# A change to a kernel

A Trainium2 kernel in raw Bass. Each change is traced through the code before it is run; then its result is given, and at the end why.

## The inputs

From the reference program:

~~~python
kernel_name = 'mk_decoder_postln_d1_seqx_r4_7a6ce6'
~~~

The reference program's inputs, by name, type and shape:

~~~text
x: float32 [4, 512, 256]
ctx_1024: float32 [4, 512, 256]
L0_attn_Wq: float32 [256, 256]
L0_attn_bq: float32 [256]
L0_attn_Wk: float32 [256, 256]
L0_attn_bk: float32 [256]
L0_attn_Wv: float32 [256, 256]
L0_attn_bv: float32 [256]
L0_attn_Wo: float32 [256, 256]
L0_attn_bo: float32 [256]
L0_xattn_Wq: float32 [256, 256]
L0_xattn_bq: float32 [256]
L0_xattn_Wk: float32 [256, 256]
L0_xattn_bk: float32 [256]
L0_xattn_Wv: float32 [256, 256]
L0_xattn_bv: float32 [256]
L0_xattn_Wo: float32 [256, 256]
L0_xattn_bo: float32 [256]
L0_ffn_gate_w: float32 [256, 8]
L0_ffn_gate_b: float32 [8]
L0_ffn_w1: float32 [8, 256, 1024]
L0_ffn_b1: float32 [8, 1024]
L0_ffn_w2: float32 [8, 1024, 256]
L0_ffn_b2: float32 [8, 256]
L0_ffn_ws1: float32 [256, 1024]
L0_ffn_bs1: float32 [1024]
L0_ffn_ws2: float32 [1024, 256]
L0_ffn_bs2: float32 [256]
~~~

## The kernel

This version passes the check below. Parts that the changes do not touch are left out, as marked.

~~~python
from contextlib import ExitStack
import concourse.bass as bass
from concourse import mybir
F = mybir.dt.float32
FR = mybir.dt.float32r
I32 = mybir.dt.int32
ACT = mybir.ActivationFunctionType
ALU = mybir.AluOpType
AX = mybir.AxisListType.X
AXY = mybir.AxisListType.XY
P = 128
B, S, D = 4, 512, 256
T = B * S
NT = S // P
KD = D // P
E, HID = 8, 1024
NH = HID // P
HEADS, DH = 16, 16
HALF = HEADS // 2
PT_BANK = (0, 1, 4, 5)
QK_BANK = (6, 4, 7, 5)
UNITS = 16
SCALE1 = 1.0 / 16.0
SCALE2 = 0.25
NEG = -3.0e38
EPS = 1e-5
TILES = (2 * T + (P - 1) * E) // P
LOOPS = (TILES - 4) // 2
REST = 2 + 2 * LOOPS
SLOTS = TILES * P
CT = 2 * P
CHUNKS = T // CT
EARLY = 4
WARM = 24
WARM_B = 16
WARM_G = 5
WARM_E = 20
ROW = D + 2
# ... lines 39 to 44 stand in the diff
    return [n for n in (i - 1, i + 1) if 0 <= n < NT]
def build(nc, x_d, xT_d, cT_d, w_d, brow_d, bcol_d, gate_w_d, gate_b_d,
          w1_d, b1T_d, w2_d, b2_d, ws1_d, bs1T_d, ws2_d, bs2_d, out_d):
    ctx = ExitStack()
    with ctx:
        def sb(name, shape, dt=F, stack=ctx):
            return stack.enter_context(nc.sbuf_tensor(name, shape, dt))
# ... lines 52 to 58 stand in the diff
        ident = sb("ident", [P, P])
        zero = sb("zero", [P, 1, 1])
        causal = sb("causal", [P, P])
        brow = sb("brow", [P, 3, D])
        bcol = sb("bcol", [P, 5, KD])
        logits = sb("logits", [P, B * NT, E])
        half_pow = sb("half_pow", [P, NT])
        stats = sb("stats", [P, NT, 6])
        mv = sb("mv", [P, 2, NT, 2])
        rstd = sb("rstd", [P, 2, NT])
        var_eps = sb("var_eps", [P, 2, NT])
        gate_w = sb("gate_w", [P, KD, E])
        gate_b = sb("gate_b", [P, 1])
        pad_no = sb("pad_no", [P, TILES], I32)
        pad_end = sb("pad_end", [P, TILES, 2])
        att = ExitStack()
        W_s = [sb("w1_s", [P, 4, 2, KD, D], FR, att)]
        q_stack = sb("q_stack", [P, HEADS, S], FR, att)
        W_s.append(sb("w2_s", [P, 4, 2, KD, D], FR, att))
        k_stack = sb("k_stack", [P, HEADS // 2, S], FR, att)
        a_s = sb("a_s", [P, 2, KD, S], FR, att)
        c_s = sb("c_s", [P, 2, KD, S], FR, att)
        q_s = sb("q_s", [P, KD, 2, S], FR, att)
        k_s = sb("k_s", [P, KD, 2, S], FR, att)
# ... lines 83 to 89 stand in the diff
        x_raw = sb("x_raw", [P, KD, S], F, att)
        c_raw = sb("c_raw", [P, KD, S], F, att)
        v_wait = c_raw[:, :, :].rearrange("p k t -> p (k t)").rearrange("p (n d) -> p n d", n=NT)
        res = sb("res", [P, 2, NT, D], F, att)
        v_aug = sb("v_aug", [P, NT, HEADS, 32], F, att)
        pT = sb("pT", [P, 2, 2, 768], F, att)
        probs = pT[:, :, :, :].rearrange("p a b c -> p (a b c)")[:, 0:NT * S].rearrange(
            "p (n k) -> p n k", n=NT)
        pT_flat = pT[:, :, :, :].rearrange("p a b c -> p (a b c)")
        x2T = pT_flat[:, 0:KD * S].rearrange("p (k t) -> p k t", k=KD)
        lgT = pT_flat[:, KD * S:KD * S + P]
        raw2 = v_aug[:, :, :, :].rearrange("p a b c -> p (a b c)").rearrange(
            "p (w k n) -> p w k n", w=4, k=KD)
        attn = sb("attn", [P, NT, D], F, att)
        mx = sb("mx", [P, NT, HALF, 3], F, att)
        ncross = sb("ncross", [P, NT, HALF], F, att)
        dloc = sb("dloc", [P, 2, NT, HALF], F, att)
        wloc = sb("wloc", [P, NT, HALF], F, att)
        cw = sb("cw", [P, 4, NT, HALF], F, att)
        cmb = sb("cmb", [P, NT, HALF, DH], F, att)
        nmax = sb("nmax", [P, NT], F, att)
        den = sb("den", [P, 2, NT], F, att)
        turned = ExitStack()
        oT = sb("oT", [P, 2, 2, S], F, turned)
        oT_flat = oT[:, :, :, :].rearrange("p a b c -> p (a b c)")
        raw1 = oT_flat[:, 0:4 * KD * D].rearrange("p (w k n) -> p w k n", w=4, k=KD)
        turned.close()
        q1_s = sb("q1_s", [P, 2, KD, S], FR, att)
        att.close()
        EW = 2 * KD * HID
        mo = ExitStack()
        ws = sb("ws", [P, EW], F, mo)
# ... lines 122 to 142 left out
        R = {n: sb("r_" + n, [P, B * NT, E], F, mo) for n in
             ("t0", "oh1", "oh2", "lg2", "mask", "c0", "c1", "pos")}
        r1 = {n: sb("r1_" + n, [P, B * NT], F, mo) for n in ("m1", "i1", "m2", "i2", "e2", "g1", "g2", "s1", "s2")}
        cmp = sb("cmp", [P, E, 16], F, mo)
        cmpt = sb("cmpt", [P, TILES, E], F, mo)
        nt_e = sb("nt_e", [P, E], F, mo)
        end_e = sb("end_e", [P, E], F, mo)
        beg_e = sb("beg_e", [P, E], F, mo)
        one_e = sb("one_e", [P, E], F, mo)
        tab_f = sb("tab_f", [P, TILES], F, mo)
        table = sb("table", [P, TILES], I32, mo)
        mo.close()
        sh = ExitStack()
        sb("early", [P, (1 + EARLY) * EW], F, sh)
        ws_s = sb("ws_s", [P, 2, EW], FR, sh)
        h_s = sb("h_s", [P, 2, NH, CT], FR, sh)
        xT_s = sb("xT_s", [P, 2, KD, CT], FR, sh)
        h_full = sb("h_full", [P, NH, CT], F, sh)
        xT_full = sb("xT_full", [P, KD, CT], F, sh)
        sh.close()
        fin = ExitStack()
        sb("kept", [P, EW], F, fin)
        yl = sb("yl", [P, B, NT, 2, D], F, fin)
        stats_f = sb("stats_f", [P, B, NT, 6], F, fin)
        mean_f = sb("mean_f", [P, B, NT, 2], F, fin)
        var_f, rstd_f, bias_f = (sb(n, [P, B, NT], F, fin) for n in ("var_f", "rstd_f", "bias_f"))
        fo = sb("fo", [P, B, NT, D], F, fin)
        fin.close()
        ps = ctx.enter_context(nc.psum_tensor("ps", [P, 8, 512], F))
        names = """x_in w1_in w2_in w1_hi w1_lo wvo_ps bvo_ps bvo bq_set b_in x_raw_in c_raw_in wsplit wsplit_hi consts consts2 masks xbo pad_set pad_out
          xa_hi xa_lo qk1_ps qk1_hi qk1_lo v1_ps v1_hi v1_lo s1_ps s1_max s1_exp p1_den
# ... lines 174 to 180 stand in the diff
          ws_hi ws1_lo ws2_lo sx_out sxT_ps sxT_out sx_hi sx_lo sh_ps sh_out sh_hi sh_lo sy_ps sy_out x_sum
          xT_ps xT_out meta_in h_ps h_out hT_ps hT_out y_ps y_sum y_out y_idx
          f_x f_x0 f_step f_var f_pow f_bias f_out o_sent
          """.split()
# ... lines 185 to 194 stand in the diff
            for n, (a, b) in enumerate(PARTS):
                m = nc.tensor.matmul(out, lhs(a), rhs(b), start=first and n == 0,
                                     stop=last and n == 2, skip_group_check=check)
            return m
        @block.sync
        def _(sp):
            for i in range(4):
                sp.dma_start(raw1[:, i, :, :], w_d[i].rearrange("(k p) n -> p k n", p=P)).then_inc(s["w1_in"], 16)
            sp.dma_start(x_raw[:, :, :], xT_d[:, 0:S].rearrange("(k p) t -> p k t", p=P)).then_inc(s["x_raw_in"], 16)
            sp.dma_start(bcol[:, :, :].rearrange("p i k -> p (i k)"), bcol_d).then_inc(s["b_in"], 16)
            sp.dma_start(brow[:, :, :], brow_d.partition_broadcast(P)).then_inc(s["b_in"], 16)
            sp.dma_start(gate_w[:, :, :], gate_w_d.rearrange("(k p) e -> p k e", p=P)).then_inc(s["b_in"], 16)
            sp.dma_start(gate_b[:, :], gate_b_d.rearrange("(p o) -> p o", o=1)).then_inc(s["b_in"], 16)
            for i in range(4):
                sp.dma_start(raw2[:, i, :, :], w_d[4 + i].rearrange("(k p) n -> p k n", p=P)).then_inc(s["w2_in"], 16)
            for b in range(B):
                sp.dma_start(X[:, NT * b:NT * b + NT, :],
                             x_d[b * S:(b + 1) * S, :].rearrange("(n p) d -> p n d", p=P)).then_inc(s["x_in"], 16)
            sp.dma_start(c_raw[:, :, :], cT_d[:, 0:S].rearrange("(k p) t -> p k t", p=P)).then_inc(s["c_raw_in"], 16)
            sp.wait_ge(s["pad_set"], 4)
# ... lines 215 to 236 stand in the diff
                            for par in range(2):
                                r, at = 32 * sec + 16 * par, HALF + PAIRS * par + g0
                                sp.dma_start(q_stack[r:r + 16, at:at + PAIRS // 2, :].bitcast(F),
                                             q_rows[part].rearrange("(a r g) t -> a r g t", a=2, g=PAIRS)
                                             [par][:, g0:g0 + PAIRS // 2, :]).then_inc(part_done, 16)
            def aug_rows(b, h):
                sp.wait_ge(s["augT_out"], 2 * b + h + 1)
                sp.dma_start(q_stack[96:100, h * HALF:(h + 1) * HALF, :].bitcast(F),
                             augT[:, :].bitcast(F)).then_inc(s["aug_in"], 16)
            def body(b, first, last):
                nb = (b + 1) % B
                if first:
# ... lines 249 to 256 stand in the diff
                    sp.dma_start(x_raw[:, :, :], xT_d[:, bass.ts(nb, S)].rearrange("(k p) t -> p k t", p=P))\
# ... lines 258 to 264 stand in the diff
                                 ws2_d.rearrange("(k p) n -> p k n", p=P)).then_inc(s["ws_in"], 16)
# ... lines 266 to 280 stand in the diff
            body(B - 1, False, True)
            sp.wait_ge(s["lgT_out"], B)
            sp.wait_ge(s["x_kept"], 2 * B)
            sp.wait_ge(s["pad_out"], 32)
            sp.dma_start(b1T[:, 0:NH], bs1T_d).then_inc(s["eb_in"], 16)
            sp.dma_start(b1T[:, NH:], b1T_d).then_inc(s["eb_in"], 16)
            sp.dma_start(b2b[:, 0, :], bs2_d.partition_broadcast(P)).then_inc(s["eb_in"], 16)
            sp.dma_start(b2b[:, 1:, :], b2_d.partition_broadcast(P)).then_inc(s["eb_in"], 16)
            def load_expert(e):
                sp.dma_start(we[:, e, 0:KD * HID].rearrange("p (k n) -> p k n", k=KD),
                             w1_d[e].rearrange("(k p) n -> p k n", p=P)).then_inc(s["we_in"], 16)
                sp.dma_start(we[:, e, KD * HID:].rearrange("p (k n) -> p k n", k=NH),
                             w2_d[e].rearrange("(k p) n -> p k n", p=P)).then_inc(s["we_in"], 16)
            for e in range(EARLY):
                load_expert(e)
            for q in range(2):
                sp.wait_ge(st_sent[q], 16 * 2 * T // P // 2)
            sp.wait_ge(s["sxT_ps"], CHUNKS)
            for q in range(2):
                sp.dma_start(xs[:, q, :], slot_rows[q * P:(q + 1) * P, 0:D]).then_inc(xs_in[q], 16)
            sp.dma_start(meta[:, :, :], slot_rows[:, D:].rearrange("(i p) m -> p i m", p=P)).then_inc(s["meta_in"], 16)
            def rows_ahead(i, q):
                t = 2 * i + q
                sp.wait_ge(s["xT_ps"], t + 1)
                sp.dma_start(xs[:, q, :], slot_rows[bass.ts(t + 2, P), 0:D]).then_inc(xs_in[q], 16)
            sp.wait_ge(s["we_in"], 32 * EARLY)
            sp.wait_ge(s["sy_ps"], CHUNKS)
            for i in range(E - EARLY):
                load_expert(EARLY + i)
# ... lines 310 to 319 left out
            for b in range(B):
                sp.dma_start(yl[:, b, :, :, :],
                             pair_out[2 * b * S:2 * (b + 1) * S, :].rearrange("(n p k) d -> p n k d", p=P, k=2))\
                    .then_inc(yl_in[b], 16)
            for b in range(B):
                sp.wait_ge(s["f_out"], b + 1)
                sp.dma_start(out_d[b * S:(b + 1) * S, :].rearrange("(n p) d -> p n d", p=P),
                             fo[:, b, :, :]).then_inc(s["o_sent"], 16)
            sp.wait_ge(s["o_sent"], 16 * B)
        @block.gpsimd
        def _(pool):
            def split(dst, src, free, hi, lo, n):
                for sem_, value in free:
                    pool.wait_ge(s[sem_], value)
                nc.gpsimd.tensor_tensor(dst[:, 0, :, :], src[:, :, :], zero[:, :, :].broadcast_to([P, KD, S]), ALU.add)\
                    .then_inc(s[hi], 1)
                pool.wait_ge(s[hi], n + 1)
                nc.gpsimd.tensor_tensor(dst[:, 1, :, :], src[:, :, :], dst[:, 0, :, :].bitcast(F), ALU.subtract)\
                    .then_inc(s[lo], 1)
            nc.gpsimd.memset(zero[:, :, :], 0.0).then_inc(s["zeroed"], 1)
            pool.wait_ge(s["zeroed"], 1)
            split(a_s, x_raw, (("x_raw_in", 16),), "xa_hi", "xa_lo", 0)
            nc.gpsimd.memset(ident[:, :], 0.0).then_inc(s["consts"], 1)
            nc.gpsimd.memset(causal[:, :], 0.0).then_inc(s["consts"], 1)
            nc.gpsimd.memset(half_pow[:, :], -0.5).then_inc(s["consts"], 1)
            pool.wait_ge(s["consts"], 3)
            nc.gpsimd.affine_select(out=ident[:, :], in_=ident[:, :], compare_op=ALU.not_equal, fill=1.0,
                                    base=0, pattern=[[-1, P]], channel_multiplier=1).then_inc(s["consts"], 1)
            nc.gpsimd.affine_select(out=causal[:, :], in_=causal[:, :], compare_op=ALU.is_ge, fill=NEG,
                                    base=0, pattern=[[-1, P]], channel_multiplier=1).then_inc(s["consts"], 1)
            pool.wait_ge(s["consts"], 5)
            nc.gpsimd.tensor_copy(mask_s[:, 0, :], ident[:, :]).then_inc(s["consts"], 1)
# ... lines 352 to 358 stand in the diff
            nc.gpsimd.memset(pad_end[:, :, :], 0.0).then_inc(s["pad_set"], 1)
            nc.gpsimd.iota(pad_no[:, :], pattern=[[P, TILES]], base=2 * T, channel_multiplier=1).then_inc(s["pad_set"], 1)
            pool.wait_ge(s["pad_set"], 3)
            nc.gpsimd.tensor_copy(pad_end[:, :, 0], pad_no[:, :]).then_inc(s["pad_set"], 1)
            pool.wait_ge(s["w2_in"], 16 * 4)
            for i in range(4):
                nc.gpsimd.tensor_copy(W_s[1][:, i, 0, :, :], raw2[:, i, :, :]).then_inc(s["wsplit_hi"], 1)
            for i in range(4):
                pool.wait_ge(s["wsplit_hi"], i + 1)
                nc.gpsimd.tensor_tensor(W_s[1][:, i, 1, :, :], raw2[:, i, :, :],
                                        W_s[1][:, i, 0, :, :].bitcast(F), ALU.subtract).then_inc(s["wsplit"], 1)
            pool.wait_ge(s["b_in"], 64)
            pool.wait_ge(s["x_in"], 16 * B)
            pool.wait_ge(s["bvo"], 1)
            for b in range(B):
                Xb = X[:, NT * b:NT * b + NT, :]
                nc.gpsimd.tensor_tensor(Xb, Xb, brow[:, 0:1, :].broadcast_to([P, NT, D]), ALU.add)\
                    .then_inc(s["xbo"], 1)
            nc.gpsimd.memset(q_stack[:, :, :].bitcast(F), 0.0).then_inc(s["masks"], 1)
            nc.gpsimd.memset(mx[:, :, :, :], -NEG).then_inc(s["masks"], 1)
            pool.wait_ge(s["wsplit"], 4)
            nc.gpsimd.memset(v_aug[:, :, :, :], 0.0).then_inc(s["masks"], 1)
            pool.wait_ge(s["masks"], 3)
            nc.gpsimd.memset(v_aug[:, :, :, DH:DH + 1], 1.0).then_inc(s["masks"], 1)
            def norm_pow(c, slot):
                pool.wait_ge(s["ln_step"], 3 * c + 3)
                nc.gpsimd.tensor_tensor(rstd[:, slot, :], var_eps[:, slot, :], half_pow[:, :], ALU.pow).then_inc(s["ln_pow"], 1)
            def keep_x1(b):
                pool.wait_ge(s["x1_out"], b + 1)
# ... lines 388 to 433 left out
            pool.wait_ge(s["lgT_out"], B)
# ... lines 435 to 508 left out
        def _(act):
            def copy(out, in_, name):
                nc.scalar.activation(out, in_, ACT.Copy).then_inc(s[name], 1)
            def copy_bias(out, in_, bias, name):
                nc.scalar.activation(out, in_, ACT.Identity, bias=bias).then_inc(s[name], 1)
            def aug_rows(a, free):
# ... lines 515 to 517 left out
                copy(augT[:, :], ps[0:4 * HALF, 3, :], "augT_out")
            def glue_and_attention1(g, n, a, free):
# ... lines 520 to 531 left out
                if n is not None:
                    projected(2)
                    projected(3)
                    for j in range(2):
                        act.wait_ge(s["v1_ps"], 2 * n + j + 1)
                        copy(v_s[:, 0, 2 * j:2 * j + 2, :], ps[:, j, :].rearrange("p (n d) -> p n d", n=2), "v1_hi")
                if g is not None:
                    act.wait_ge(s["at_ps"], g + 1)
                    copy(a_s[:, 0, :, :], ps[:, 2:4, :], "at_hi")
# ... lines 541 to 545 left out
                def turned(i):
                    act.wait_ge(s["pt_ps"], NT * n + i + 1)
                    at = i * (i + 1) // 2
                    copy(pT_s[:, 0, at:at + i + 1, :],
# ... lines 550 to 559 left out
            def gate_rows(g, bank):
                act.wait_ge(s["g_ps"], g + 1)
                copy(x2T, ps[:, bank:bank + 2, :], "g_out")
# ... lines 563 to 565 left out
            def project2(b, c, g):
                def projected(j):
                    dst, blk = (k_s, q_s)[j % 2], j // 2
                    act.wait_ge(s["qk2_ps"], 4 * b + j + 1)
                    copy_bias(dst[:, blk, 0, :], ps[:, QK_BANK[j], :], bcol[:, 4 - j % 2, blk:blk + 1], "qk2_hi")
                act.wait_ge(s["x1_ps"], b + 1)
                copy(a_s[:, 0, :, :], ps[:, 4:6, :], "x1_hi")
                if g is not None:
                    gate_rows(g, 0)
                if c is not None:
                    for away in k_away + q_away:
                        act.wait_ge(away, 16 * b)
                projected(0)
                if c is not None:
                    aug_rows(c + 1, True)
                projected(1)
                if c is not None:
                    if g is not None:
                        act.wait_ge(s["cb_out"], c)
                    local_weight(c, 0)
                if g is not None:
                    gate_logits(g, 4)
                projected(2)
                projected(3)
                if c is None:
                    act.wait_ge(s["parity_set"], 1)
                    act.wait_ge(s["masks"], 1)
                for p in (0, 2):
                    act.wait_ge(s["sel_ps"], PAIRS * b + p + 1)
                    for par in range(2):
# ... lines 596 to 601 stand in the diff
                    copy(v_wait[:, 2 * i:2 * i + 2, :], ps[:, 6 + i, :].rearrange("p (n d) -> p n d", n=2), "v2_out")
            def half(a, c):
                if c is not None:
                    for u in range(UNITS):
                        m, i = u // 2, (u // 2) % NT
                        w = 2 * P * len(side_blocks(i))
                        bank = 2 if a is None and u % 2 else 4
                        at = 2 * UNITS * c + 2 * u
                        act.wait_ge(s["b_ps"], at + 1)
                        if m >= 2:
                            act.wait_ge(s["pv_done"], 8 * c + m - 1)
                        nc.scalar.activation(pT[:, m % 2, u % 2, 0:2 * P], ps[:, bank, 256:512], ACT.Exp, scale=SCALE2)\
                            .then_inc(s["b_exp"], 1)
                        act.wait_ge(s["b_ps"], at + 2)
                        nc.scalar.activation(pT[:, m % 2, u % 2, 2 * P:2 * P + w], ps[:, bank + 1, 0:w], ACT.Exp,
                                             scale=SCALE2).then_inc(s["b_exp"], 1)
                        if u == 9:
                            out_local(c, 0)
                    out_local(c, 1)
            def out_local(c, g):
                act.wait_ge(s["pv_done"], 8 * c + 4 * g + 4)
                copy(oT[:, g, 0, :], ps[:, 6, :], "oc_out")
            def local_weight(c, h):
                nc.scalar.activation(wloc[:, :, :], dloc[:, h, :, :], ACT.Exp, scale=-SCALE2).then_inc(s["w_exp"], 1)
            def body(b, first, last):
                half(2 * b, None if first else 2 * b - 1)
                glue_and_attention1(None if first else b - 1, None if last else b + 1, 2 * b, not first)
                half(2 * b + 1, 2 * b)
                if not last:
# ... lines 631 to 651 left out
            def x_turned(c, first=False):
# ... lines 653 to 655 left out
                copy(xT_full[:, :, :], ps[:, 7, :].rearrange("p (k t) -> p k t", k=KD), "sxT_out")
# ... lines 657 to 665 left out
            act.wait_ge(s["lgT_out"], B)
# ... lines 667 to 669 left out
            for i in range(2):
                copy(ws_s[:, 0, i * KD * HID:(i + 1) * KD * HID], ws[:, i * KD * HID:(i + 1) * KD * HID], "ws_hi")
# ... lines 672 to 686 left out
            def expert_tiles(table_expert):
                def x_out(t, q, reused=True):
# ... lines 689 to 691 left out
                    copy(xT[:, q, :, :], ps[:, 7 * q, 0:KD * P].rearrange("p (k t) -> p k t", k=KD), "xT_out")
# ... lines 693 to 731 left out
        def _(dve):
            def lo_of(out, full, hi, name):
                nc.vector.tensor_tensor(out, full, hi.bitcast(F), ALU.subtract).then_inc(s[name], 1)
            def lo_of_bias(out, full, bias, hi, name):
                nc.vector.scalar_tensor_tensor(out=out, in0=full, scalar=bias, in1=hi.bitcast(F),
# ... lines 737 to 739 left out
            qk_hi = W_s[0][:, 0:2, 0, :, :].rearrange("p w k n -> p w (k n)")
            for i, scale in enumerate((SCALE1, 1.0)):
                nc.vector.tensor_scalar(qk_hi[:, i, :], qk[:, i, :], scale, None, ALU.mult).then_inc(s["w1_hi"], 1)
            for i, scale in enumerate((SCALE1, 1.0)):
                dve.wait_ge(s["w1_hi"], i + 1)
                nc.vector.scalar_tensor_tensor(out=W_s[0][:, i, 1, :, :].rearrange("p k n -> p (k n)"), in0=qk[:, i, :],
# ... lines 746 to 750 left out
            vo_hi = W_s[0][:, 2, 0, :, :].rearrange("p k n -> p (k n)")
            nc.vector.tensor_copy(vo_hi, ps[:, 0, :]).then_inc(s["w1_hi"], 1)
            dve.wait_ge(s["w1_hi"], 3)
            lo_of(W_s[0][:, 2, 1, :, :].rearrange("p k n -> p (k n)"), ps[:, 0, :], vo_hi, "w1_lo")
            dve.wait_ge(s["bvo_ps"], 1)
            nc.vector.tensor_tensor(brow[:, 0, :], ps[:, 1, 0:D], brow[:, 0, :], ALU.add).then_inc(s["bvo"], 1)
            nc.vector.memset(k_stack[96:P, :, :].bitcast(F), 1.0).then_inc(s["k_ones"], 1)
            dve.wait_ge(s["consts"], 5)
            nc.vector.tensor_reduce(parity[:, :], ident[:, :].rearrange("p (k a r) -> p a k r", a=2, r=DH), AXY, ALU.max)\
                .then_inc(s["parity_set"], 1)
# ... lines 761 to 764 left out
            def norm_var(c, slot):
                at = 3 * c
                dve.wait_ge(s["ln_step"], at + 1)
# ... lines 768 to 771 left out
                dve.wait_ge(s["ln_step"], at + 2)
# ... lines 773 to 809 left out
            def glue_and_attention1(g, n, kept):
# ... lines 811 to 835 left out
                def turned(i):
                    dve.wait_ge(s["pt_hi"], NT * n + i + 1)
                    at = i * (i + 1) // 2
                    lo_of(pT_s[:, 1, at:at + i + 1, :],
                          ps[:, PT_BANK[i], 0:(i + 1) * P].rearrange("p (j q) -> p j q", q=P),
                          pT_s[:, 0, at:at + i + 1, :], "pt_lo")
# ... lines 842 to 860 left out
                    residual1(n)
            def gates(b, bank):
                dve.wait_ge(s["lgT_ps"], b + 1)
                nc.vector.tensor_copy(logits[:, bass.ts(b, NT), :],
                                      ps[:, bank, P:2 * P].rearrange("p (n e) -> p n e", e=32)[:, :, 0:E]).then_inc(s["lgT_out"], 1)
            def project2(b, g, c):
                def projected(j):
                    t, blk = (k_s, q_s)[j % 2], j // 2
                    dve.wait_ge(s["qk2_hi"], 4 * b + j + 1)
                    lo_of_bias(t[:, blk, 1, :], ps[:, QK_BANK[j], :], bcol[:, 4 - j % 2, blk:blk + 1], t[:, blk, 0, :],
                               "qk2_lo")
                dve.wait_ge(s["x1_hi"], b + 1)
                lo_of(a_s[:, 1, :, :], ps[:, 4:6, :], a_s[:, 0, :, :], "x1_lo")
                projected(0)
                projected(1)
                if c is not None:
                    if g is None:
                        dve.wait_ge(s["pad_out"], 32)
                    combine(c, 0)
                if g is not None:
                    gates(g, 4)
                projected(2)
                projected(3)
                if c is None:
                    dve.wait_ge(s["parity_set"], 1)
                    dve.wait_ge(s["masks"], 1)
                for p in (1, 3):
                    dve.wait_ge(s["sel_ps"], PAIRS * b + p + 1)
                    for par in range(2):
# ... lines 890 to 895 stand in the diff
            def half(a, c, h, ln=None):
                if a is not None:
                    for u in range(UNITS):
                        p, n = u // NT, u % NT
                        k0, nb = max(n - 1, 0), 3 if 0 < n < NT - 1 else 2
                        r0 = k0 - n + 1
                        dve.wait_ge(s["a_ps"], UNITS * a + u + 1)
                        nc.vector.tensor_reduce(mx[:, n, 2 * p:2 * p + 2, r0:r0 + nb],
                                                ps[:, 2 * (u % 2):2 * (u % 2) + 2, 0:nb * P].rearrange("p h (b k) -> p h b k", k=P),
                                                AX, ALU.max, negate=True).then_inc(s["a_red"], 1)
                        if ln is not None:
                            norms(u, *ln)
                        if u == 9 and c is not None:
                            out_cross(c, 0)
                    at = 3 * a
                    by_pair = lambda x: x.rearrange("p n (a g) -> p n g a", a=2)
                    ncross4 = ncross[:, :, :].rearrange("p n (g a) -> p n g a", a=2)
                    dloc4 = dloc[:, h, :, :].rearrange("p n (g a) -> p n g a", a=2)
                    dve.wait_ge(s["a_red"], UNITS * a + UNITS)
                    nc.vector.tensor_reduce(ncross[:, :, :], mx[:, :, :, :], AX, ALU.min).then_inc(s["aug_step"], 1)
                    dve.wait_ge(s["aug_step"], at + 1)
                    nc.vector.tensor_tensor(dloc[:, h, :, :], mx[:, :, :, 1], ncross[:, :, :], ALU.subtract)
                    nc.vector.tensor_copy(by_pair(aug[:, :, 0, :]), ncross4).then_inc(s["aug_step"], 1)
                    dve.wait_ge(s["aug_step"], at + 2)
                    nc.vector.tensor_tensor(by_pair(aug[:, :, 1, :]), ncross4, by_pair(aug[:, :, 0, :]).bitcast(F), ALU.subtract)
                    nc.vector.tensor_copy(by_pair(aug[:, :, 2, :]), dloc4).then_inc(s["aug_step"], 1)
                    dve.wait_ge(s["aug_step"], at + 3)
                    nc.vector.tensor_tensor(by_pair(aug[:, :, 3, :]), dloc4, by_pair(aug[:, :, 2, :]).bitcast(F), ALU.subtract)\
                        .then_inc(s["aug_ready"], 1)
                elif c is not None:
# ... lines 926 to 928 left out
            def combine(c, h):
                def part(k, lo, hi):
                    x = ps[:, 0:NT, :].rearrange("p n (c g j d) -> p n c (g j) d", c=2, g=2, j=4)
                    return x[:, :, k, :, lo:hi]
                l_loc = part(0, DH, DH + 1).rearrange("p n j o -> p n (j o)")
                l_side = part(1, DH, DH + 1).rearrange("p n j o -> p n (j o)")
                at = 6 * c
                k = [0]
                def link(ins):
                    k[0] += 1
                    ins.then_inc(s["cb_step"], 1)
                    dve.wait_ge(s["cb_step"], at + k[0])
# ... lines 941 to 947 left out
                nc.vector.tensor_tensor(cmb[:, :, :, :], part(1, 0, DH),
# ... lines 949 to 951 left out
                link(nc.vector.tensor_tensor(av, part(0, 0, DH),
# ... lines 953 to 1013 left out
            dve.wait_ge(s["lgT_out"], B)
# ... lines 1015 to 1019 left out
            dve.wait_ge(s["lgT_out"], B)
# ... lines 1021 to 1060 left out
            for k, (g, sl) in enumerate((("g1", "s1"), ("g2", "s2"))):
# ... lines 1062 to 1136 left out
        def _(pe):
            def keep_clock(n, w=None, bank=5):
                w = W_s[1][:, 0, 0, :, :].rearrange("p k n -> p (k n)") if w is None else w
                for _ in range(n):
# ... lines 1141 to 1162 left out
            def glue_and_attention1(g, n, a, c, done):
                w = W_s[0]
# ... lines 1165 to 1220 left out
                if g is not None:
                    pe.wait_ge(s["at_lo"], g + 1)
                    rows_of(2, a_s, W_s[1], 3, "w2_ps")
# ... lines 1224 to 1255 left out
            def project2(b, c, g):
                w = W_s[1]
                def projected(j):
                    src, blk = (c_s, a_s)[j % 2], j // 2
                    for k in range(KD):
                        m = mm3(pe, ps[:, QK_BANK[j], :], lambda l: w[:, 1 - j % 2, l, k, blk * P:(blk + 1) * P],
                                lambda l: src[:, l, k, :], k == 0, k == KD - 1)
                    m.then_inc(s["qk2_ps"], 1)
                if c is None:
                    pe.wait_ge(s["wsplit"], 4)
                pe.wait_ge(s["x1_out"], b + 1)
                turn(4, rows_of_res(0), "x1_ps")
                if g is not None:
                    pe.wait_ge(s["a_red"], UNITS * (c + 2))
                    pe.wait_ge(s["x2_out"], g + 1)
                    turn(0, rows_of_res(1), "g_ps")
                pe.wait_ge(s["ctx_lo"], b + 1)
                if c is not None:
                    pe.wait_ge(s["oc_out"], 2 * c + 2)
                projected(0)
                if c is not None:
                    aug_rows(c + 1)
                pe.wait_ge(s["x1_lo"], b + 1)
                projected(1)
                if c is not None:
                    if g is not None:
                        pe.wait_ge(s["g_out"], g + 1)
                    turn_out(c, c + 1)
                if g is not None:
                    pe.wait_ge(s["qk2_lo"], 4 * b + 2)
                    gate_logits(g, 4)
                projected(2)
                if g is not None:
# ... lines 1289 to 1295 stand in the diff
                pe.wait_ge(s["qk2_lo"], 4 * b + 2)
                for p in range(PAIRS):
                    for l in range(2):
# ... lines 1299 to 1308 stand in the diff
                    pe.wait_ge(s["lgT_out"], g + 1)
            def half(b, a, c, ha, hc, full, v2=None):
                def pv_local(m):
                    g, i = m // NT, m % NT
                    pe.wait_ge(s["b_exp"], 2 * (UNITS * c + 2 * m + 2) - 1)
                    if i == 0 and (full or g):
                        pe.wait_ge(s["oc_out"], 2 * c + g)
                    for j in range(4):
                        nc.tensor.matmul(ps[32 * j:32 * j + 32, 6, i * P:(i + 1) * P],
                                         v_aug[:, i, hc * HALF + 4 * g + j, :],
                                         pT[:, m % 2, j // 2, (j % 2) * P:(j % 2 + 1) * P],
                                         start=True, stop=True, skip_group_check=True)
                def pv_sides(m):
                    g, i = m // NT, m % NT
                    sides = side_blocks(i)
                    pe.wait_ge(s["b_exp"], 2 * (UNITS * c + 2 * m + 2))
                    if i == 0 and (full or g):
                        pe.wait_ge(s["os_out"], 2 * c + g)
                    w = len(sides) * P
                    for j in range(4):
                        out = ps[32 * j:32 * j + 32, 7, :].rearrange("p (n q) -> p n q", q=P)[:, sides[0]:sides[-1] + 1:2, :]
                        last = nc.tensor.matmul(
                            out, v_aug[:, i, hc * HALF + 4 * g + j, :],
                            pT[:, m % 2, j // 2, 2 * P + (j % 2) * w:2 * P + (j % 2 + 1) * w].rearrange("p (n q) -> p n q", q=P),
                            start=i == 0, stop=True, skip_group_check=True)
                    last.then_inc(s["pv_done"], 1)
                if c is not None:
                    pe.wait_ge(s["k_ones"], 1)
                    pe.wait_ge(s["aug_in"], 16 * (c + 1))
                for u in range(UNITS):
                    if a is not None:
# ... lines 1340 to 1346 stand in the diff
                            pe.wait_ge(s["sel_act"], 2 * b + u + 1)
                            pe.wait_ge(s["sel_dve"], 2 * b + u + 1)
                        if u >= 2:
                            pe.wait_ge(s["a_red"], UNITS * a + u - 1)
                        for j in range(2):
                            m = nc.tensor.matmul(ps[:, 2 * (u % 2) + j, 0:nb * P],
                                                 q_stack[0:96, ha * HALF + PAIRS * j + p, n * P:(n + 1) * P],
                                                 k_stack[0:96, ha * (HALF // 2) + p, k0 * P:(k0 + nb) * P],
                                                 start=True, stop=True)
                        m.then_inc(s["a_ps"], 1)
                    if c is not None:
                        g, i, p = u // 8, (u // 2) % NT, hc * (HALF // 2) + 2 * (u // 8) + u % 2
                        bank = 2 if a is None and u % 2 else 4
                        old = u - 1 if a is not None else u - 2
                        waits = old >= 0 or (a is not None and full)
                        if waits:
                            pe.wait_ge(s["b_exp"], 2 * (UNITS * c + old) + 1)
                        sides = side_blocks(i)
                        at = hc * HALF + p % PAIRS
                        qv = q_stack[:, at:at + PAIRS + 1:PAIRS, :]
                        nc.tensor.matmul(ps[:, bank, 256:512].rearrange("p (h q) -> p h q", h=2),
                                         k_stack[0:100, p, i * P:(i + 1) * P], qv[0:100, :, i * P:(i + 1) * P],
                                         start=True, stop=True).then_inc(s["b_ps"], 1)
                        if waits:
                            pe.wait_ge(s["b_exp"], 2 * (UNITS * c + old) + 2)
                        w = 2 * len(sides) * P
                        nc.tensor.matmul(ps[:, bank + 1, 0:w].rearrange("p (h n q) -> p h n q", h=2, q=P),
                                         k_stack[0:98, p, i * P:(i + 1) * P],
                                         qv[0:98, :, :].rearrange("p h (n q) -> p h n q", q=P)[:, :, sides[0]:sides[-1] + 1:2, :],
# ... lines 1376 to 1394 left out
            def body(b, first, last):
# ... lines 1396 to 1404 left out
                else:
# ... lines 1406 to 1414 left out
                    pe.wait_ge(s["lgT_out"], b)
# ... lines 1416 to 1437 left out
            def shared_hidden(c, first=False):
                pe.wait_ge(s["sx_lo"], c + 1)
                for j in range(NH // 2):
                    if not first:
                        pe.wait_ge(s["sh_out"], 4 * c + j - 3)
                    for i in range(2):
                        for k in range(KD):
                            at = k * HID + (2 * j + i) * P
                            m = mm3(pe, ps[:, j, i * CT:(i + 1) * CT], lambda l: ws_s[:, l, at:at + P],
                                    lambda l: xT_s[:, l, k, :], k == 0, k == KD - 1)
                    m.then_inc(s["sh_ps"], 1)
            def shared_output(c, first=False):
                if not first:
                    pe.wait_ge(s["sy_out"], c)
                for h in range(NH):
                    if h % (NH // 2) == 0:
                        pe.wait_ge(s["sh_lo"], 2 * c + h // (NH // 2) + 1)
                    at = KD * HID + h * D
                    for n in range(2):
                        m = mm3(pe, ps[:, 4 + n, 0:D], lambda l: h_s[:, l, h, n * P:(n + 1) * P],
                                lambda l: ws_s[:, l, at:at + D], h == 0, h == NH - 1)
# ... lines 1459 to 1567 left out
def kernel(**inputs):
# ... lines 1569 to 1575 left out
    order = np.arange(D).reshape(2, PAIRS, 2, DH).transpose(0, 2, 3, 1).reshape(D)
# ... lines 1577 to 1592 left out
    t = {n: nc.dram_tensor(f"in_{n}", arrays[f"in_{n}"].shape, F, kind="ExternalInput").ap() for n in lay}
    out = nc.dram_tensor("out", (T, D), F, kind="ExternalOutput").ap()
# ... lines 1595 to 1597 left out
    return r.results[0]["out"].reshape(B, S, D)
~~~

## The check

Each version is built for the chip and then run in the instruction-level simulator with its race detector on. The run must end, and the outputs must be finite and agree with the reference within bounds. A version can fail by a data race, a semaphore race, a deadlock, NaN or inf, wrong values, a read of memory that it has not written, or a refusal by the build. The simulator fills memory that was never written with NaN and refuses most reads of bytes that still belong to an earlier tile. The race detector takes semaphore waits and drains, with what follows from them, as order. Queue order serves between TensorE's matmuls and transposes, except in the row-tile case below; on another engine it does not order a compute instruction's write after an earlier compute instruction's read, whatever the distance. It also counts as data races, when nothing orders them, two engines on one PSUM bank and 32-partition quadrant, reads included; two matmuls from different row tiles of one tiling mode into one bank and quadrant; and two Pool instructions in which different Q7 cores both read or both write the same 16 partitions, the cores being counted from each operand's start partition. A wait on an engine's compute instruction covers its earlier compute instructions. Most reads of SBUF or PSUM bytes last written under another tensor's name are refused, padding included.

## Change 1, to the kernel above

~~~diff
--- before.py
+++ after.py
@@ -39,6 +39,7 @@
 PARTS = ((0, 0), (0, 1), (1, 0))
 PAIRS = HALF // 2
 KEY_DMAS = 3
+KEY_BANK = (6, 7, 4, 5)
 LATE_DMAS = 2 * 3
 STACK = 96
 def side_blocks(i):
@@ -52,7 +53,7 @@
         def sem(name):
             return ctx.enter_context(nc.semaphore(name))
         slot_rows = nc.dram_tensor("slot_rows", (SLOTS, ROW), F, kind="Internal").ap()
-        k_rows = nc.dram_tensor("k_rows", (2, 2, P, S), F, kind="Internal").ap()
+        k_rows = nc.dram_tensor("k_rows", (2, P, S), F, kind="Internal").ap()
         q_rows = nc.dram_tensor("q_rows", (2, P, S), F, kind="Internal").ap()
         pair_out = nc.dram_tensor("pair_out", (2 * T + SLOTS, D), F, kind="Internal").ap()
         X = sb("X", [P, B * NT, D])
@@ -83,7 +84,7 @@
         v_s = sb("v_s", [P, 2, NT, D], FR, att)
         pT_s = sb("pT_s", [P, 2, NT * (NT + 1) // 2, P], FR, att)
         mask_s = sb("mask_s", [P, 2, P], FR, att)
-        sel = W_s[0][:, 3, :, :, :].rearrange("p l k n -> p (l k n)")[:, 0:PAIRS * 160].rearrange("p (g c) -> p g c", g=PAIRS)
+        sel = W_s[0][:, 3, :, :, :].rearrange("p l k n -> p (l k n)")[:, 0:PAIRS * 224].rearrange("p (g c) -> p g c", g=PAIRS)
         parity = sb("parity", [P, 2], F, att)
         aug = sb("aug", [P, NT, 4, HALF], FR, att)
         augT = sb("augT", [4 * HALF, S], FR, att)
@@ -174,7 +175,7 @@
           pt_ps pt_hi pt_lo w1_ps ln_res ln_step ln_pow x1_out x2_sub x2_out x_kept zeroed k_ones
           x1_ps x1_hi x1_lo ctx_hi ctx_lo qk2_ps qk2_hi qk2_lo aug_in v_set
           a_ps a_red aug_step aug_ready augT_ps augT_out b_ps b_exp pv_done oc_out os_out
-          sel_set parity_set sel_ps sel_act sel_dve
+          sel_set parity_set sel_ps sel_act sel_dve ksel_ps ksel_act ksel_dve
           cb_ps w_exp cb_step cb_out v2_ps v2_out at_ps at_hi at_lo w2_ps
           g_ps g_out lg_ps lg_out lgT_ps lgT_out
           ws_in we_in eb_in r_step r_exp r_exp_in r_ps table_ready slots_ready
@@ -185,10 +186,8 @@
         s = {n: sem("s_" + n) for n in names}
         xs_in, yw_sent, st_step, st_sent = ([sem(f"s_{n}{q}") for q in range(2)]
                                             for n in ("xs_in", "yw_sent", "st_step", "st_sent"))
-        k_away = [sem(f"s_k_away{h}_{part}") for h in range(2) for part in ("hi", "lo")]
-        q_away = [sem(f"s_q_away_{part}") for part in ("hi", "lo")]
-        stacked = [sem(f"s_stacked{h}") for h in range(2)]
-        stacked_late = sem("s_stacked_late")
+        k_away, q_away = ([sem(f"s_{n}_away_{part}") for part in ("hi", "lo")] for n in "kq")
+        stacked, stacked_late = sem("s_stacked"), sem("s_stacked_late")
         yl_in = [sem(f"s_yl_in{b}") for b in range(B)]
         block = ctx.enter_context(nc.Block())
         def mm3(pe, out, lhs, rhs, first=True, last=True, check=False):
@@ -215,22 +214,22 @@
             sp.dma_start(slot_rows[:, 0:D].rearrange("(i p) d -> p i d", p=P),
                          attn[:, 0:1, :].broadcast_to([P, TILES, D])).then_inc(s["pad_out"], 16)
             sp.dma_start(slot_rows[:, D:].rearrange("(i p) d -> p i d", p=P), pad_end[:, :, :]).then_inc(s["pad_out"], 16)
-            def keys_away(b, h):
+            def keys_away(b):
                 for part, ready in enumerate(("qk2_hi", "qk2_lo")):
-                    sp.wait_ge(s[ready], 4 * b + 2 * h + 1)
-                    sp.dma_start(k_rows[h, part], k_s[:, h, part, :].bitcast(F)).then_inc(k_away[2 * h + part], 16)
+                    sp.wait_ge(s[ready], 4 * b + 3)
+                    sp.dma_start(k_rows[part], k_s[:, 1, part, :].bitcast(F)).then_inc(k_away[part], 16)
             def queries_away(b):
                 for part, ready in enumerate(("qk2_hi", "qk2_lo")):
                     sp.wait_ge(s[ready], 4 * b + 4)
                     sp.dma_start(q_rows[part], q_s[:, 1, part, :].bitcast(F)).then_inc(q_away[part], 16)
-            def stack_keys(b, h):
+            def stack_keys(b):
                 for part, secs in ((0, (0, 2)), (1, (1,))):
-                    sp.wait_ge(k_away[2 * h + part], 16 * b + 16)
+                    sp.wait_ge(k_away[part], 16 * b + 16)
                     for sec in secs:
-                        sp.dma_start(k_stack[32 * sec:32 * sec + 32, h * PAIRS:(h + 1) * PAIRS, :].bitcast(F),
-                                     k_rows[h, part].rearrange("(r g) t -> r g t", g=PAIRS)).then_inc(stacked[h], 16)
+                        sp.dma_start(k_stack[32 * sec:32 * sec + 32, PAIRS:2 * PAIRS, :].bitcast(F),
+                                     k_rows[part].rearrange("(r g) t -> r g t", g=PAIRS)).then_inc(stacked, 16)
             def stack_queries(b):
-                for part_done, g0 in ((stacked[1], 0), (stacked_late, PAIRS // 2)):
+                for part_done, g0 in ((stacked, 0), (stacked_late, PAIRS // 2)):
                     for part, secs in ((0, (0, 1)), (1, (2,))):
                         sp.wait_ge(q_away[part], 16 * b + 16)
                         for sec in secs:
@@ -249,8 +248,7 @@
                     sp.wait_ge(s["masks"], 1)
                 else:
                     sp.wait_ge(s["b_ps"], 2 * UNITS * (2 * b - 1))
-                stack_keys(b, 0)
-                keys_away(b, 1)
+                keys_away(b)
                 queries_away(b)
                 if not last:
                     sp.wait_ge(s["xa_lo"], b + 1)
@@ -258,7 +256,7 @@
                         .then_inc(s["x_raw_in"], 16)
                 else:
                     sp.wait_ge(s["w1_ps"], 2 * B)
-                    sp.wait_ge(s["sel_ps"], PAIRS * B)
+                    sp.wait_ge(s["ksel_ps"], PAIRS * B)
                     sp.dma_start(ws[:, 0:KD * HID].rearrange("p (k n) -> p k n", k=KD),
                                  ws1_d.rearrange("(k p) n -> p k n", p=P)).then_inc(s["ws_in"], 16)
                     sp.dma_start(ws[:, KD * HID:].rearrange("p (k n) -> p k n", k=NH),
@@ -266,15 +264,13 @@
                 aug_rows(b, 0)
                 if not first:
                     sp.wait_ge(s["b_ps"], 2 * UNITS * (2 * b))
-                stack_keys(b, 1)
+                stack_keys(b)
                 stack_queries(b)
                 if not last:
                     sp.wait_ge(s["v_set"], b + 1)
                     sp.dma_start(c_raw[:, :, :], cT_d[:, bass.ts(nb, S)].rearrange("(k p) t -> p k t", p=P))\
                         .then_inc(s["c_raw_in"], 16)
-                    keys_away(b + 1, 0)
                 aug_rows(b, 1)
-            keys_away(0, 0)
             body(0, True, False)
             with sp.Fori(1, B - 1) as b:
                 body(b, False, False)
@@ -352,7 +348,7 @@
             nc.gpsimd.tensor_copy(mask_s[:, 1, :], causal[:, :]).then_inc(s["consts"], 1)
             nc.gpsimd.memset(sel.bitcast(F), 0.0).then_inc(s["sel_set"], 1)
             pool.wait_ge(s["sel_set"], 1)
-            for at in (0, 32, 128):
+            for at in (0, 32, 128, 192):
                 nc.gpsimd.tensor_copy(sel[:, :, at:at + 32], ident[:, :].rearrange("p (c g) -> p g c", g=PAIRS))\
                     .then_inc(s["sel_set"], 1)
             nc.gpsimd.memset(attn[:, 0, :], 0.0).then_inc(s["pad_set"], 1)
@@ -596,6 +592,8 @@
                         last = nc.scalar.activation(q_stack[0:STACK, PAIRS * par + p, :], ps[0:STACK, p, :], ACT.Copy,
                                                     scale=parity[0:STACK, par:par + 1])
                     last.then_inc(s["sel_act"], 1)
+                    act.wait_ge(s["ksel_ps"], PAIRS * b + p + 1)
+                    copy(k_stack[0:STACK, p, :], ps[0:STACK, KEY_BANK[p], :], "ksel_act")
                 act.wait_ge(s["ctx_lo"], b + 1)
                 for i in range(2):
                     act.wait_ge(s["v2_ps"], 2 * b + i + 1)
@@ -890,6 +888,8 @@
                         last = nc.vector.tensor_scalar(q_stack[0:STACK, PAIRS * par + p, :], ps[0:STACK, p, :],
                                                        parity[0:STACK, par:par + 1], None, ALU.mult)
                     last.then_inc(s["sel_dve"], 1)
+                    dve.wait_ge(s["ksel_ps"], PAIRS * b + p + 1)
+                    nc.vector.tensor_copy(k_stack[0:STACK, p, :], ps[0:STACK, KEY_BANK[p], :]).then_inc(s["ksel_dve"], 1)
             def out_cross(c, g):
                 dve.wait_ge(s["pv_done"], 8 * c + 4 * g + 4)
                 nc.vector.tensor_copy(oT[:, g, 1, :], ps[:, 7, :]).then_inc(s["os_out"], 1)
@@ -1289,7 +1289,7 @@
                     gates(g, 4)
                 projected(3)
                 if c is None:
-                    pe.wait_ge(s["sel_set"], 4)
+                    pe.wait_ge(s["sel_set"], 5)
                     pe.wait_ge(s["masks"], 1)
                 else:
                     pe.wait_ge(s["cb_out"], c + 1)
@@ -1299,10 +1299,19 @@
                         m = nc.tensor.matmul(ps[0:STACK, p, :], sel[:, p, 64 * l:64 * l + STACK], q_s[:, 0, l, :],
                                              start=l == 0, stop=l == 1)
                     m.then_inc(s["sel_ps"], 1)
+                for p, at in enumerate((1, 3, None, 4)):
+                    if at is not None:
+                        pe.wait_ge(s["qk2_lo"], 4 * b + at)
+                    elif g is not None:
+                        pe.wait_ge(s["lgT_out"], g + 1)
+                    for l in range(2):
+                        m = nc.tensor.matmul(ps[0:STACK, KEY_BANK[p], :], sel[:, p, (128, 96)[l]:(128, 96)[l] + STACK],
+                                             k_s[:, 0, l, :], start=l == 0, stop=l == 1)
+                    m.then_inc(s["ksel_ps"], 1)
                 for i in range(2):
-                    pe.wait_ge(s["qk2_lo"], 4 * b + 1 + 2 * i)
+                    pe.wait_ge(s[("ksel_act", "ksel_dve")[i]], 2 * b + 1)
                     rows_of(6, c_s, w, 2, "v2_ps", i)
-                pe.wait_ge(s["qk2_lo"], 4 * b + 4)
+                pe.wait_ge(s["ksel_dve"], 2 * b + 2)
                 if c is None:
                     keep_clock(WARM, bank=5)
                 if g is not None:
@@ -1340,7 +1349,11 @@
                         p, n = u // NT, u % NT
                         k0, nb = max(n - 1, 0), 3 if 0 < n < NT - 1 else 2
                         if u == 0:
-                            pe.wait_ge(stacked[ha], 16 * (KEY_DMAS + (LATE_DMAS if ha else 0)) * (b + 1))
+                            if ha:
+                                pe.wait_ge(stacked, 16 * (KEY_DMAS + LATE_DMAS) * (b + 1))
+                            else:
+                                pe.wait_ge(s["ksel_act"], 2 * b + 2)
+                                pe.wait_ge(s["ksel_dve"], 2 * b + 2)
                         if ha and u == UNITS // 2:
                             pe.wait_ge(stacked_late, 16 * LATE_DMAS * (b + 1))
                         if not ha and u < 2:
~~~

### Trace

1. The diff in order:
 - `KEY_BANK = (6, 7, 4, 5)`: PSUM banks for four new key products.
 - `k_rows` in DRAM shrinks from (2, 2, P, S) to (2, P, S).
 - `sel` widens from 160 to 224 columns per pair, inside `W_s[0][:, 3]`.
 - New semaphores `ksel_ps`, `ksel_act`, `ksel_dve`; `k_away` becomes two, `stacked` one.
 - SP: `keys_away` and `stack_keys` now serve block 1 only; the block 0 calls go; the `ws` load waits on `ksel_ps`.
 - Pool: a fourth copy into `sel`, at 192.
 - ACT and DVE: each copies two pairs of keys from PSUM into `k_stack[0:96, p]`.
 - PE: `sel_set` wait of 5, eight key matmuls, changed waits ahead of `v2_ps`, and `ksel_*` waits at u == 0 of an even half.

2. Bounds of `sel`. `W_s[0][:, 3]` holds 2*2*256 = 1024 elements; 4*224 = 896 fit. The Pool increments `sel_set` once for the memset and four times in the copies, so 5 is right. The copies wait for `sel_set` 1, and `ident` is complete by `pool.wait_ge(s["consts"], 5)`.

3. Do the selector windows form the stack that the DMAs formed? Blocks of 32 lie at 0, 32, 128 and 192. For keys, l = 0 takes columns 128..223: ones at output rows 0..31 and 64..95, from hi. l = 1 takes 96..191: columns 128..159 give rows 32..63, from lo, and 192 is just outside. The old DMAs put part 0 in sections 0 and 2, part 1 in section 1. The same. Queries with l = 1 use columns 64..159, which do not reach 192. Within a block, `sel[:, g, c]` is `ident[:, 4c+g]`, so row c of pair g comes from partition 4c+g, as in `"(r g) t -> r g t"`. Exact selection by ones leaves hi and lo unchanged.

4. Operand legality: stationary [128, 96], moving [128, 512], output 512 fp32 in one bank; the Trainium skill limits a matmul output to one bank of 512 fp32. ACT and DVE read PSUM and write SBUF at partition 0. The destination dtype is FR, as for `q_stack`. All 96 rows by 512 columns are written by the l = 0 matmul with `start`, so no unwritten PSUM is read.

5. Is each key bank free before its matmul? `QK_BANK` is (6, 4, 7, 5), for k0, q0, k1, q1.
 - p = 0, bank 6: held k0. `qk2_lo` 4b+1 follows DVE's read, which itself waited for ACT's `qk2_hi`.
 - p = 1, bank 7: held k1; wait 4b+3.
 - p = 2, bank 4: held q0, with 4b+2 already waited, then the gate results. DVE's last read there is `gates`, which increments `lgT_out`; PE waits g+1.
 - p = 3, bank 5: held q1; wait 4b+4.
 `k_s[:, 0, 1]` is complete at 4b+1. Banks closed.

6. Who next writes those banks? `rows_of(6, c_s, w, 2, "v2_ps", i)` writes bank 6 after `ksel_act` 2b+1, which is ACT's p = 0 copy, and bank 7 after `ksel_dve` 2b+1, DVE's p = 1 copy. `keep_clock(WARM, bank=5)` comes after `ksel_dve` 2b+2, DVE's p = 3 copy. Bank 4 is the one not covered there: ACT's p = 2 copy may still be running when project2 ends. The next visible writer is the `b_ps` matmul in `half`, after the u == 0 `a` matmuls, and those wait for `ksel_act` 2b+2. The body lines that join the two routines are partly left out; no printed line touches bank 4 in between.

7. Could the engines block each other? PE issues all four query selections without waiting for ACT or DVE between them, then the keys. ACT finishes projected(0..3) before its loop p = 0, 2; DVE does the same before p = 1, 3. Thus 4b+3 and 4b+4 arrive without any ksel copy. DVE's `gates` precedes projected(2), so `lgT_out` g+1 arrives too; the PE lines that feed it precede projected(3). ACT at p = 0 waits for `ksel_ps` 4b+1, p = 2 for 4b+3; DVE for 4b+2 and 4b+4. For b = 0 that is 1, 3, 2, 4; for b = 3 it is 13, 15, 14, 16. No cycle.

8. Does writing `k_stack` pairs 0..3 overtake older reads? The readers are `a` = 2(b-1) and `c` = 2(b-1), both on PE. ACT and DVE wait for `ksel_ps`, incremented by a PE matmul in project2(b). PE's `aug_rows(c + 1)` and `oc_out` 2c+2 in that routine place it after those halves. A wait covers earlier PE instructions, so the reads are ordered. The new readers at u == 0 wait for both counts at 2b+2, which covers all four pairs; `c` = 2b reads later still. Rows 96..99 still come from the `k_ones` memset.

9. Does the next ACT write of `k_s[:, 0]` race with the key matmuls? It waits for `qk2_ps` 4(b+1)+1, incremented by a later PE matmul. DVE's lo write waits for that ACT result. For `k_s[:, 1]`, ACT waits for `k_away` 16*b on both semaphores; each gains 16 per batch, one DMA.

10. DMA counts. `stacked` per batch: keys 2+1 = 3, early queries 4+2 = 6, hence 9 = `KEY_DMAS + LATE_DMAS`. PE waits 16*9*(b+1): 144 at b = 0, 576 at b = 3, the full count issued so far. Could DMAs of the next batch supply it early? `stack_keys(b+1)` needs `k_away` 16(b+1)+16, hence `qk2_hi` of project2(b+1), after PE passed the wait. `stacked_late` stays at 6 per batch.

11. Reuse of `k_rows`: `keys_away(b)` overwrites what `stack_keys(b-1)` read. The Trainium skill, in "DMA: Bandwidth & Descriptors", says one queue does not order them. The order is: reads complete, `stacked`, PE in half 2b-1, project2(b), `qk2_hi` 4b+3, SP. Closed. The destination pairs 4..7 were last read for c = 2b-1; `b_ps` at 2*UNITS*2b covers that.

12. Removed SP work: without `keys_away(b + 1, 0)`, `aug_rows(b, 1)` may issue earlier. It still waits for `augT_out` 2b+2, from project2(b+1), after half 2b, where c = 2b-1 read rows 96..99 of heads 8..15. The `masks` wait for the first body remains.

13. The final `ws` load covers 4096 elements from the start of `att`, exactly `w1_s`, `sel` included. The last reader of `sel` is now the last key matmul; `ksel_ps` PAIRS*B = 16 covers it, and `sel_ps` work is earlier on PE. project2(3) needs only DMAs of SP's body(2), so this wait ends.

14. Semaphores: three added, two `k_away` and one `stacked` removed, net zero. Whether columns 640..895 of `W_s[0][:, 3]` serve anything else is in left-out lines; printed writes use `W_s[0]` slots 0 to 2 only.

15. Nothing found fails. The riskiest new access is ACT's read of bank 4 at p = 2, closed by `pe.wait_ge(s["ksel_act"], 2 * b + 2)`. The forecast is a pass, with some doubt left by the unprinted body lines.

Verdict before the run: it passes the check (chance of passing: 87 in 100).

### Result

The version passed the check. It also gave the right result on a Trainium2 chip.

## Why change 1 passed

A near version failed with a data race:

~~~text
RaceCondition: Single-core race (core 0)
WRITE(ws) without proper synchronization with prior op READ(w1_s) which is PE instruction #1683, but this WRITE is only synchronized with PE instructions through #1682. The current op is SDMA packets on HWDGE queue of SP (qSPDynamicHW) engines 0,1,2,3,4,5,6,7,8,9,10,11,12,13,14,15 (#94 on engine 0).
Prior Instruction I-5517 :  PE Matmult wait:S[s_qk2_lo]>=R[PE_tmp_5004] out=[dt.float32@ps_set+3072:[[4096, 96], [1, 512]]] in=[dt.float32r@k_s_set:[[2048, 128], [1, 512]], dt.float32r@w1_s_set+3200:[[4096, 128], [1, 96]]] start_tensor_calc=True stop_tensor_calc=False tile_size=(128, 128) tile_position=(0, 0) 
[cut]
~~~

From that version to this one:

~~~diff
--- before.py
+++ after.py
@@ -257,5 +257,5 @@
                 else:
                     sp.wait_ge(s["w1_ps"], 2 * B)
-                    sp.wait_ge(s["sel_ps"], PAIRS * B)
+                    sp.wait_ge(s["ksel_ps"], PAIRS * B)
                     sp.dma_start(ws[:, 0:KD * HID].rearrange("p (k n) -> p k n", k=KD),
                                  ws1_d.rearrange("(k p) n -> p k n", p=P)).then_inc(s["ws_in"], 16)
~~~

The easiest place to break is the load of `ws` in the last SP body. It writes `EW` = 4096 elements at the start of the space that `att` gave back. `w1_s`, also 4*2*2*256 = 4096 elements, held that space, and `sel` is a view of the first 896 of its last 1024.

The change moves the last read of `sel` from the query selections to the key selections, so `sel_ps` no longer marks the end of its use. The line `sp.wait_ge(s["ksel_ps"], PAIRS * B)` does. The 16th increment is on the last key matmul, and by the checker's stated rule a wait on an engine's compute instruction covers its earlier compute instructions.

The near version kept `sel_ps`. Its message names the pair: SP's write of `ws` against PE #1683, with order only through #1682. That read is at `w1_s_set+3200`, which is 3072 + 128, the window `sel[:, 0, 128:224]`. Its output at `ps_set+3072` is bank 6, `KEY_BANK[0]`, and its moving operand is `k_s`. So #1683 is the first key matmul, and #1682 is likely the last query selection.

The deciding rule comes from the checker's statement and the message. The near version on a chip: not run.

The trace in hindsight. The forecast was right. Step 13 decided it: "The last reader of `sel` is now the last key matmul; `ksel_ps` PAIRS*B = 16 covers it", the very line in which the near version differs. The closing step ranked bank 4 as the riskiest access instead, though the printed near failure lies in step 13's line.



Steps 6 and 14 rested partly on left-out lines: what touches bank 4 between `project2` and `half`, and whether columns 640..895 of `W_s[0][:, 3]` have another user. Step 7 leaned on partly unprinted gate lines. The pass settles these doubts for the simulator, and the chip run gave the right result.

To carry over. When a change adds later reads of a scratch view whose memory a DMA then reuses under another name, check that the DMA's wait counts the new last reader, not the former one.
